# A change to a kernel

A Trainium2 kernel in raw Bass. Each change is traced through the code before it is run; then its result is given, and at the end why.

## The inputs

From the reference program:

~~~python
kernel_name = 'mk_prb_d1_jaxref_r4_5be171'
~~~

The reference program's inputs, by name, type and shape:

~~~text
L0_attn_x: float32 [8, 512, 256]
L0_attn_WQ: float32 [256, 256]
L0_attn_WK: float32 [256, 256]
L0_attn_WV: float32 [256, 256]
L0_attn_WO: float32 [256, 256]
L0_ffn_Wq: float32 [16, 256, 64]
L0_ffn_Wk: float32 [16, 256, 64]
L0_ffn_Wv: float32 [16, 8, 256, 64]
L0_ffn_Wo: float32 [16, 8, 64, 256]
L0_ffn_Wsel_v: float32 [16, 8, 256]
L0_ffn_Wsel_o: float32 [16, 8, 256]
L0_ffn_ln1_g: float32 [256]
L0_ffn_ln1_b: float32 [256]
L0_ffn_ln2_g: float32 [256]
L0_ffn_ln2_b: float32 [256]
L0_ffn_W1: float32 [256, 1024]
L0_ffn_b1: float32 [1024]
L0_ffn_W2: float32 [1024, 256]
L0_ffn_b2: float32 [256]
~~~

## The kernel

This version passes the check below. Parts that the changes do not touch are left out, as marked.

~~~python
from contextlib import ExitStack
import concourse.bass as bass
from concourse import mybir
B, S, D = 8, 512, 256
H = 16
CA = D // H
P, E = 64, 8
F = 1024
NROT = 32
HALF = NROT // 2
EPS = 1e-5
NP = 128
TT = S // NP
KC = D // NP
FC = F // NP
HP = H // 2
# ... lines 17 to 20 left out
STK = 6 * CA
STRIP = 2 * CA
BIG = 1e30
SIG_ONE = 17.4
PAIRS = B * HP
SLOTS = 8
UNITS = 2 * SLOTS
PRO, FIRST, INNER, LAST, TAIL = range(5)
# ... lines 29 to 65 left out
        return kind in (INNER, LAST, TAIL)
    if job[0] in AHEAD:
        return kind in (PRO, FIRST, INNER)
    return kind in (FIRST, INNER, LAST)
# ... lines 70 to 79 left out
def w_at(kind, it, job):
    i = W_BASE[kind] + W_JOBS[kind].index(job)
    return i % 2, it * (NW // 2) + i // 2, it * NW + i
# ... lines 83 to 88 left out
        if kind in (FIRST, INNER, LAST):
# ... lines 90 to 101 left out
def build(nc, x, wqk, wv, wo, w_out, w1, w2, b1, rows, ident, ident_h, mask, rope, rank, out):
# ... lines 103 to 111 left out
    with ExitStack() as ctx:
        def sb(name, shape, dt=f32):
            return ctx.enter_context(nc.sbuf_tensor(name, shape, dt))
        def sem(name):
            return ctx.enter_context(nc.semaphore(name))
        ident_sb = sb("ident_sb", [NP, NP])
# ... lines 118 to 121 left out
        b1_sb = sb("b1_sb", [NP, FC])
        zero_hb = sb("zero_hb", [NP, S], bf16)
        primer = sb("primer", [1, 8])
        wq_st = sb("wq_st", [NP, KC * NPROJ])
        st = sb("st", [NP, 2, 2 * S])
        wq_h = sb("wq_h", [NP, KC, NPROJ], f32r)
        wq_l = sb("wq_l", [NP, KC, NPROJ], f32r)
        wv_h = sb("wv_h", [NP, 2, KC, S], f32r)
        wv_l = sb("wv_l", [NP, 2, KC, S], f32r)
        wo_h = sb("wo_h", [NP, E, D], f32r)
        wo_l = sb("wo_l", [NP, E, D], f32r)
        xx = sb("xx", [NP, 2, 2, KC, S // 2], f32r)
# ... lines 134 to 137 left out
        go = sb("go", [NP, E, S])
# ... lines 139 to 143 left out
        q_h = sb("q_h", [NP, S], f32r)
        q_l = sb("q_l", [NP, S], f32r)
        k_h = sb("k_h", [NP, S], f32r)
        k_l = sb("k_l", [NP, S], f32r)
# ... lines 148 to 156 left out
        probs = sb("probs", [NP, 2, 2, S])
# ... lines 158 to 161 left out
        u_h = sb("u_h", [NP, 2, S], f32r)
        u_l = sb("u_l", [NP, 2, S], f32r)
        a_out = sb("a_out", [4 * STRIP, S])
# ... lines 165 to 169 left out
        best = sb("best", [NP, TT * 4])
        rest = rot[:, 0].rearrange("q t g c -> q g t c")
        pe8 = pt_e[:].rearrange("q j t s -> q (j t) s")
        pc8 = pt_c[:].rearrange("q j t s -> q (j t) s")
        def rows_view(ap):
            return ap.rearrange("q a (c n) -> q (a c) n", n=D)
        x_sb = [rows_view(pc8[:, 2 * i:2 * i + 2]) for i in range(2)]
        xn = [rows_view(pc8[:, 4 + 2 * i:6 + 2 * i]) for i in range(2)]
# ... lines 178 to 190 stand in the diff
        scale = oo[:, 1]
# ... lines 192 to 198 stand in the diff
        tbank = bank[4:6]
        wbank = bank[6:8]
        consts_in = sem("consts_in")
        zeroed = sem("zeroed")
        xa_in = [sem("xa_in0"), sem("xa_in1")]
        wq_in = sem("wq_in")
        st_in = [sem("st_in0"), sem("st_in1")]
        wsplit_step = sem("wsplit_step")
        wq_split = sem("wq_split")
        wv_split = [sem("wv_split0"), sem("wv_split1")]
        wo_split = [sem("wo_split0"), sem("wo_split1")]
        norm_step = sem("norm_step")
# ... lines 211 to 225 left out
        w_full = sem("w_full")
# ... lines 227 to 244 left out
        u_ready = sem("u_ready")
        uh_done = sem("uh_done")
        ul_done = sem("ul_done")
        o_done = sem("o_done")
        y_free = sem("y_free")
        a_stored = sem("a_stored")
        den_in = sem("den_in")
        rden_made = sem("rden_made")
        rden_out = sem("rden_out")
# ... lines 254 to 259 stand in the diff
        s1_ready = sem("s1_ready")
        acc_ready = sem("acc_ready")
        resid_ready = sem("resid_ready")
        fin_step = sem("fin_step")
        fin_ready = sem("fin_ready")
        out_stored = sem("out_stored")
        cbank = {"w0": bank[6], "w1": bank[7], "y0": bank[2], "y1": bank[3],
                 "f0": bank[4], "f1": bank[5], "z0": bank[0], "z1": bank[1]}
        def s1T_at(b):
            return max(0, 2 * b - 1)
        def wo_at(b):
            return 2 * b + 2 if b < B - 1 else 2 * b + 1
        block = ctx.enter_context(nc.Block())
        @block.sync
        def _(sp):
            for dst, src in ((ident_sb[:], ident), (ident_hb[:], ident_h), (mask_sb[:], mask), (rope_sb[:], rope),
                             (rank_sb[:], rank), (b1_sb[:], b1)):
# ... lines 277 to 279 left out
            def load_wv(p, j):
                sp.dma_start(st[:, j], wv[bass.ds(p, 1), :, j].rearrange("o q c -> (o q) c")).then_inc(st_in[j], 16)
            def load_wo(p, j):
                sp.dma_start(st[:, j], wo[bass.ds(p, 1), :, j].rearrange("o q c -> (o q) c")).then_inc(st_in[j], 16)
# ... lines 284 to 305 left out
            def load_x(b, half):
                sp.dma_start(xx.bitcast(f32)[:, half].rearrange("q l k c -> q (l k c)"), xs_d[bass.ds(b, 1), half].rearrange("o q c -> (o q) c")).then_inc(x_in[half], 16)
# ... lines 308 to 322 left out
            def v_full(kind, it, i):
                sp.wait_ge(w_full, w_at(kind, it, ("V", i))[2] + 1)
# ... lines 325 to 328 left out
            def load_scale(it):
                sp.wait_ge(rden_stored, it * 64 + 64)
                for j in range(2):
                    sp.dma_start(scale[j * P:(j + 1) * P, :], scale_d[j].rearrange("t a c -> (t a c)").unsqueeze(0).to_broadcast([P, S])).then_inc(scale_in, 16)
            def body(p, b, kind, before=None, after=None, weights=False, more=False):
                it = p * B + b
                if weights:
                    sp.wait_ge(wq_split, p + 1)
                    load_wq(p + 1)
                    for j in range(2):
                        sp.wait_ge(wo_split[j], p + 1)
                        load_wv(p + 1, j)
                if before is not None:
                    store_a(*before, kind, it)
                    sp.wait_ge(u_ready, it * E - E // 2)
# ... lines 344 to 356 left out
                if before is not None:
                    sp.wait_ge(u_ready, it * E)
# ... lines 359 to 367 left out
            def middle(p):
                with sp.Fori(1, B - 2) as b:
                    body(p, b, INNER, before=(p, b - 1), after=(p, b + 2))
            def ends(p):
                body(p, B - 2, INNER, before=(p, B - 3), after=(p + 1, 0), weights=True)
                body(p, B - 1, INNER, before=(p, B - 2), after=(p + 1, 1), more=True)
            body(0, 0, FIRST, after=(0, 2))
            middle(0)
            ends(0)
            with sp.Fori(1, HP - 1) as p:
                body(p, 0, INNER, before=(p - 1, B - 1), after=(p, 2))
                middle(p)
# ... lines 380 to 387 stand in the diff
            sp.wait_ge(v_ready, 8 * PAIRS)
            sp.dma_start(w_out_sb, w_out).then_inc(c_in, 16)
            store_a(HP - 1, B - 1, TAIL, PAIRS - 1)
# ... lines 391 to 403 stand in the diff
                        sp.dma_start((aT, aT_late)[g][:, k], a_d[b, g, k * HP // 2:(k + 1) * HP // 2, :, 0:CA, :].rearrange("p j c s -> (p j) c s")).then_inc(aT_in, 16)
                    sp.dma_start(rden_b[:, k], rden_d[b, k * HP:(k + 1) * HP].unsqueeze(1).to_broadcast([HP, CA, S])).then_inc(aT_in, 16)
            sp.wait_ge(rden_made, 1)
            sp.dma_start(rden_d.rearrange("b h s -> (b h) s"), rden_all).then_inc(rden_out, 16)
            sp.wait_ge(rden_out, 16)
            sp.wait_ge(ul_done, E * PAIRS)
            sp.wait_ge(o_done, E * PAIRS)
            load_aT(0)
            for b in range(B):
                if b + 1 < B:
                    sp.wait_ge(c_full["w1"], wo_at(b) + 1)
                    load_aT(b + 1)
                sp.wait_ge(fin_ready, b + 1)
                sp.dma_start(out_v[b], fin).then_inc(out_stored, 16)
                if b + 2 < B:
                    load = sp.dma_start(x_c[b % 2], x_v[b + 2])
                    load.then_inc(xc_in[b % 2], 16)
            sp.wait_ge(out_stored, B * 16)
        @block.gpsimd
        def _(pool):
            nc.gpsimd.memset(zero_hb[:], 0.0).then_inc(zeroed, 1)
# ... lines 425 to 428 left out
            def halves(high, low, src, zeros, step, done):
                nc.gpsimd.tensor_tensor(high, src, zeros, ALU.add).then_inc(wsplit_step, 1)
                pool.wait_ge(wsplit_step, step)
                nc.gpsimd.tensor_tensor(low, src, high.bitcast(f32), ALU.subtract).then_inc(done, 1)
            def split_wq(p):
                pool.wait_ge(wq_in, 16 * p + 16)
                halves(wq_h[:], wq_l[:], wq_st[:].rearrange("q (k n) -> q k n", k=KC),
                       zero_hb[:, None, 0:NPROJ].to_broadcast([NP, KC, NPROJ]), 5 * p + 1, wq_split)
            def split_wv(p, j):
                pool.wait_ge(st_in[j], 32 * p + 16)
                halves(wv_h[:, j], wv_l[:, j], st[:, j].rearrange("q (k n) -> q k n", k=KC),
                       zero_hb[:, None, :].to_broadcast([NP, KC, S]), 5 * p + 2 + j, wv_split[j])
            def split_wo(p, j):
                pool.wait_ge(st_in[j], 32 * p + 32)
                es = slice(j * E // 2, (j + 1) * E // 2)
# ... lines 444 to 449 stand in the diff
                    low = nc.gpsimd.tensor_tensor(x_low[b % 2][k], y_sb[:, b, k], x_high[b % 2][k].bitcast(f32), ALU.subtract)
                low.then_inc(xl_ready, 1)
            early = {0: lambda: split_wq(0), 1: lambda: split_wv(0, 0), 2: lambda: split_wv(0, 1),
                     3: lambda: split_wo(0, 0), 4: lambda: split_wo(0, 1)}
            for b in range(B):
                split_x(b)
                if b in early:
                    early[b]()
            def body(kind, it, p=None, wv_next=False, wo_now=False):
# ... lines 459 to 461 left out
                def proj_done():
                    for t in (TT - 2, TT - 1):
                        at, prior, _ = w_at(kind, it, ("P", t))
# ... lines 465 to 468 left out
                def do(job):
                    name, e = job
                    if name == "VC":
                        if kind != FIRST:
                            pool.wait_ge(w_full, w_at(kind, it, ("AT", 0))[2] + 1)
                        pool.wait_ge(v_ready, it * 8 + 8)
                        nc.gpsimd.tensor_tensor(v_sb[:].rearrange("q t j c -> q (t j c)"), v_next[:].rearrange("q t j c -> q (t j c)"), zero_hb[:], ALU.add).then_inc(vc_ready, 1)
                    elif name == "UL":
                        of = it - 1 if kind != TAIL else it
                        pool.wait_ge(uh_done, of * E + e + 1)
                        nc.gpsimd.tensor_tensor(u_l[:, e % 2], uf[:, e % 2], u_h.bitcast(f32)[:, e % 2], ALU.subtract).then_inc(ul_done, 1)
                    elif name == "RP":
# ... lines 481 to 484 left out
                        if e == 0:
                            nc.gpsimd.tensor_tensor(rot[:, 0], a, cos, ALU.mult)
                            nc.gpsimd.tensor_tensor(rot[:, 1], c, sin, ALU.mult)
                        else:
                            nc.gpsimd.tensor_tensor(rot[:, 2], a, sin, ALU.mult)
                            nc.gpsimd.tensor_tensor(rot[:, 3], c, cos, ALU.mult).then_inc(pool_step, 1)
                    elif name == "RS":
                        step(1)
                        nc.gpsimd.tensor_tensor(a, rot[:, 0], rot[:, 1], ALU.subtract)
                        nc.gpsimd.tensor_tensor(c, rot[:, 2], rot[:, 3], ALU.add).then_inc(rope_ready, 1)
                    elif name == "RA":
                        pool.wait_ge(part_high, n * 2 + 1)
                        pool.wait_ge(rope_ready, n + 1)
                        nc.gpsimd.tensor_tensor(rest, src, part[:, :, :, 0, :], ALU.subtract).then_inc(pool_step, 1)
                    elif name == "PC":
                        step(2)
                        pool.wait_ge(part_high, n * 2 + 2)
                        nc.gpsimd.tensor_tensor(part[:, :, :, 2, :], rest, part[:, :, :, 1, :], ALU.subtract).then_inc(pool_step, 1)
                for s in range(SLOTS):
                    for job in fill(kind, POOL_FILL, s):
# ... lines 505 to 510 stand in the diff
                if wo_now:
                    pool.wait_ge(o_done, it * E)
                    split_wo(p, 1)
                if wv_next:
                    for j in range(2):
                        pool.wait_ge(w_full, w_at(kind, it, ("V", 5 + 2 * j))[2] + 1)
                        split_wv(p + 1, j)
            body(PRO, 0)
            body(FIRST, 0)
            with pool.Fori(1, B - 2) as b:
                body(INNER, b)
            body(INNER, B - 2, 0, wv_next=True)
            body(INNER, B - 1)
            with pool.Fori(1, HP - 1) as p:
                body(INNER, p * B, p, wo_now=True)
                with pool.Fori(1, B - 2) as b:
                    body(INNER, p * B + b)
                body(INNER, p * B + (B - 2), p, wv_next=True)
                body(INNER, p * B + (B - 1))
            body(INNER, PAIRS - B, HP - 1, wo_now=True)
            with pool.Fori(1, B - 1) as b:
# ... lines 532 to 550 stand in the diff
            pe.wait_ge(zeroed, 3)
            def turn_in(b):
                pe.wait_ge(xn_ready, b + 1)
                for k in range(KC):
                    i = b % 2 * KC + k
                    if b > 1:
                        pe.wait_ge(a_free[i], b // 2)
                    for t in range(TT):
                        mm = nc.tensor.transpose(bank[i][:, t * NP:(t + 1) * NP], xn[b % 2][:, t, k * NP:(k + 1) * NP], ident_sb[:])
                    mm.then_inc(a_full[i], 1)
# ... lines 561 to 564 left out
            def three(out, chunks):
                n = 0
                for lh, ll, rh, rl in chunks:
                    for lhs, rhs in ((lh, rh), (lh, rl), (ll, rh)):
                        n += 1
                        last = nc.tensor.matmul(out, lhs, rhs, start=n == 1, stop=n == 3 * len(chunks))
                return last
            def scores(s, n, first=False, low_ready=lambda i: None):
# ... lines 573 to 576 left out
                if s % 2 == 0:
                    for i, (q, k) in enumerate(((q_h, k_h), (q_l, k_h), (q_h, k_l))):
                        if i > 0:
                            low_ready(i - 1)
                        for j in range(2):
                            rows_j = slice(j * P, (j + 1) * P)
                            mm = nc.tensor.matmul(sbank[j][:], q[rows_j, qs], k[rows_j, :], start=i == 0, stop=i == 2)
                            if i == 2:
                                mm.then_inc(s_full, 1)
# ... lines 586 to 589 left out
            def body(kind, it):
# ... lines 591 to 601 left out
                def turn(s):
                    for j in range(2):
                        o = t_bank(j, ("turn", s))
                        pe.wait_ge(exp_done, it * UNITS + 2 * s + j + 1)
                        for c in range(TT if s % 2 == 0 else s // 2 + 1):
                            mm = nc.tensor.transpose(o[:, c * NP:(c + 1) * NP], probs[:, s % 2, j, c * NP:(c + 1) * NP], ident_sb[:])
# ... lines 608 to 623 left out
                def turn_heads(i):
                    o = w_bank(("QK", i))
                    pe.wait_ge(rope_ready, n + 1)
                    for t in range(TT):
                        mm = nc.tensor.transpose(o[:, t * NP:(t + 1) * NP], raw[:, t, i * NP:(i + 1) * NP], ident_sb[:])
                    mm.then_inc(w_full, 1)
                def turn_stack(i):
                    o = t_bank(i, ("ST", i))
                    pe.wait_ge(stack_ready, n + 1)
                    for g in range(2):
                        for t in range(TT):
                            mm = nc.tensor.transpose(o.bitcast(bf16)[0:STK, (g * TT + t) * NP:(g * TT + t + 1) * NP],
# ... lines 636 to 643 left out
                def attend():
# ... lines 645 to 647 left out
                    for k in range(TT):
                        for j in range(2):
                            mm = nc.tensor.matmul(o[j * P:(j + 1) * P, :], v_sb[:, k, j, :], pt_e[:, j, k, :], start=k == 0, stop=k == TT - 1)
                    mm.then_inc(w_full, 1)
                def attend_causal():
# ... lines 653 to 655 left out
                    for ks in ((0, 1), (3, 2)):
                        for g, k in enumerate(ks):
                            for j in range(2):
                                c = slice((2 * g + j) * STRIP, (2 * g + j + 1) * STRIP)
                                mm = nc.tensor.matmul(o[c, k * NP:S], va[:, k, j, :], pt_c[:, j, k, k * NP:S], start=k < 2, stop=k > 1, skip_group_check=True)
                    mm.then_inc(w_full, 1)
                def mix(e):
# ... lines 663 to 668 left out
                    for i in range(KC):
                        c = slice(i * NP, (i + 1) * NP)
                        for k, (w, u) in enumerate(((wo_h, u_h), (wo_h, u_l), (wo_l, u_h))):
                            mm = nc.tensor.matmul(ybank[i][:], w[:, e, c], u[:, e % 2], start=e == 0 and k == 0, stop=e == E - 1 and k == 2,
                                                  skip_group_check=True)
# ... lines 674 to 696 left out
                def stack_turned():
                    for i in range(2):
                        if kind == FIRST:
                            pe.wait_ge(t_free[i], t_at(PRO, 0, i, ("ST", i)) + 1)
                        elif kind == INNER or kind == LAST:
                            pe.wait_ge(t_free[i], t_at(INNER, it, i, ("ST", i)) + 1 - NT[i])
# ... lines 703 to 724 left out
            pe.wait_ge(y_free, PAIRS + 1)
            pe.wait_ge(exp_done, PAIRS * UNITS)
            for i in range(2):
                at, prior, _ = w_at(TAIL, PAIRS - 1, (("AT", "AC")[i], 0))
                pe.wait_ge(w_free[at], prior + 1)
            for i in range(2):
                pe.wait_ge(t_free[i], t_at(LAST, PAIRS - 1, i, ("turn", 7)) + 1)
            def c_bank(name, at):
                if at > 0:
                    pe.wait_ge(c_free[name], at)
                return cbank[name]
            def turn_y(b):
                for i in range(2):
                    o = c_bank(f"y{i}", b)
                    for t in (2 * i, 2 * i + 1):
                        for k in range(KC):
                            mm = nc.tensor.transpose(o[:, (t % 2) * D + k * NP:(t % 2) * D + (k + 1) * NP], y_sb[:, b, k, t * NP:(t + 1) * NP], ident_sb[:])
                    mm.then_inc(c_full[f"y{i}"], 1)
            def turn_s1(b):
                pe.wait_ge(s1_ready, b + 1)
                for k in range(KC):
                    o = c_bank(f"w{k}", s1T_at(b))
                    for t in range(TT):
                        mm = nc.tensor.transpose(o[:, t * NP:(t + 1) * NP], s1[b % 2][:, t, k * NP:(k + 1) * NP], ident_sb[:])
                    mm.then_inc(c_full[f"w{k}"], 1)
            def hidden(b, f):
                if f == 0:
# ... lines 752 to 760 stand in the diff
                    for t in (2 * i, 2 * i + 1):
                        for k in range(chunks):
                            mm = nc.tensor.matmul(o[:, (t % 2) * D:(t % 2 + 1) * D], lhs[:, k, t * NP:(t + 1) * NP], w[:, k, :], start=k == 0, stop=k == chunks - 1)
# ... lines 764 to 782 stand in the diff
            nc.scalar.activation(primer[:, 0:1], ident_sb[0:1, 0:1], ACT.Copy).then_inc(a_stored, 16)
            def roots(n):
                act.wait_ge(var_ready, n + 1)
                nc.scalar.activation(root[:], var[:], ACT.Sqrt).then_inc(root_ready, 1)
            def turned_in(b):
                if b > 1:
                    act.wait_ge(xs_out[b % 2], 64 * (b // 2))
                for k in range(KC):
                    i = b % 2 * KC + k
                    act.wait_ge(a_full[i], b // 2 + 1)
                    nc.scalar.activation(y_sb[:, b, k, :], bank[i][:], ACT.Copy).then_inc(a_step, 1)
                    act.wait_ge(a_step, KC * b + k + 1)
                    nc.scalar.activation(x_high[b % 2][k], bank[i][:], ACT.Copy).then_inc(a_free[i], 1)
                    act.wait_ge(a_free[i], b // 2 + 1)
                    nc.scalar.activation(primer[:, 1:2], ident_sb[0:1, 0:1], ACT.Copy).then_inc(xh_ready, 1)
            for b in range(B):
                roots(b)
                turned_in(b)
            def exps(s, n):
                qt, w = s // 2, S if s % 2 == 0 else (s // 2 + 1) * NP
                for j in range(2):
                    act.wait_ge(nmax_ready, n * UNITS + 2 * s + j + 1)
                    kw = {"accum_out": den[:, qt, j:j + 1]} if s % 2 == 0 else {}
                    nc.scalar.activation(probs[:, s % 2, j, 0:w], sbank[j][:, 0:w], ACT.Exp, bias=nmax[:, 2 * s + j:2 * s + j + 1], **kw).then_inc(exp_done, 1)
            def body(kind, it):
# ... lines 808 to 814 left out
                def turned(s):
# ... lines 816 to 818 left out
                    for j in range(2):
                        act.wait_ge(t_full[j], t_at(kind, it, j, ("turn", s)) + 1)
                        nc.scalar.activation(dst[:, j, 0:m, qt * NP:(qt + 1) * NP], tbank[j][:, 0:m * NP].rearrange("q (c m) -> q c m", m=NP),
                                             ACT.Copy).then_inc(t_free[j], 1)
                def w_filled(job):
                    at, prior, total = w_at(kind, it, job)
                    act.wait_ge(w_full, total + 1)
                    return wbank[at], w_free[at]
                def do(job):
                    name, i = job
                    if name == "P":
# ... lines 830 to 833 left out
                        nc.scalar.activation(raw[:, i, :], o[:, 0:NPROJ], ACT.Copy).then_inc(free, 1)
# ... lines 835 to 846 left out
                    elif name == "PB":
                        act.wait_ge(pool_step, n * 3 + 2)
                        nc.scalar.activation(part[:, :, :, 1, :], rest, ACT.Copy).then_inc(part_high, 1)
                    elif name == "VN":
                        if kind != PRO:
                            act.wait_ge(va_ready, n)
                        nc.scalar.activation(va_next[:].rearrange("q t j c -> q t (j c)"), raw[:, :, NQK + 4 * CA:NQK + NA], ACT.Copy).then_inc(va_next_ready, 1)
                    elif name == "VA":
                        if kind != FIRST:
                            act.wait_ge(w_full, w_at(kind, it, ("AC", 0))[2] + 1)
                        act.wait_ge(va_next_ready, it + 1)
                        nc.scalar.activation(va[:, :, :, 0:CA], va_next[:], ACT.Copy).then_inc(va_ready, 1)
# ... lines 859 to 864 left out
                    elif name == "SK":
                        nc.scalar.activation(sk[:, :, 0:3, :], pk, ACT.Copy)
                        nc.scalar.activation(sk[:, :, 3:5, :], pk[:, :, 0:2, :], ACT.Copy)
                        nc.scalar.activation(sk[:, :, 5, :], pk[:, :, 0, :], ACT.Copy).then_inc(stack_ready, 1)
                    elif name == "QH":
                        o, _ = w_filled(("QK", i))
                        nc.scalar.activation((q_h, k_h)[i][:], o[:], ACT.Copy, scale=(P ** -0.5, 1.0)[i]).then_inc(qk_high, 1)
                    elif name == "SO":
                        act.wait_ge(t_full[i], t_at(kind, it, i, ("ST", i)) + 1)
                        nc.scalar.activation(stackT[:, 2 * i:2 * i + 2, :], tbank[i].bitcast(bf16)[0:STK, :].rearrange("q (g s) -> q g s", g=2),
                                             ACT.Copy, scale=(CA ** -0.5, 1.0)[i]).then_inc(t_free[i], 1)
                    elif name == "AC":
                        o, free = w_filled(job)
                        act.wait_ge(a_stored, 32 * of + 16)
                        nc.scalar.activation(a_out[:], o[:], ACT.Copy).then_inc(free, 1)
                    else:
                        act.wait_ge(u_ready, of * E + i + 1)
                        act.wait_ge(o_done, of * E + i - 1) if kind == TAIL or i > 1 else None
                        nc.scalar.activation(u_h[:, i % 2], uf[:, i % 2], ACT.Copy).then_inc(uh_done, 1)
# ... lines 884 to 889 left out
                for s in range(SLOTS):
                    if s < SLOTS - 1:
                        exps(s + 1, it)
                    elif kind != LAST:
                        exps(0, n)
                    for job in fill(kind, ACT_FILL, s):
                        do(job)
                    turned(s)
            body(PRO, 0)
            body(FIRST, 0)
            with act.Fori(1, PAIRS - 1) as it:
                body(INNER, it)
            body(LAST, PAIRS - 1)
            body(TAIL, PAIRS - 1)
# ... lines 904 to 923 stand in the diff
            dve.wait_ge(zeroed, 3)
            nc.vector.memset(primer[:, 2:3], 0.0).then_inc(y_free, 1)
            nc.vector.memset(rden[:], 0.0)
            nb = 0
            def made(ins):
                nonlocal nb
                nb += 1
                ins.then_inc(norm_step, 1)
                dve.wait_ge(norm_step, nb)
            def normalize(dst, src, n):
                for t in range(TT):
                    last = nc.vector.bn_stats(stats[:, t, :], src(t))
                made(last)
                for t in range(TT):
                    last = nc.vector.bn_aggr(mv[:, t, :], stats[:, t, :])
                made(last)
                nc.vector.tensor_scalar(var[:], mv[:, :, 1], EPS, None, ALU.add).then_inc(var_ready, 1)
                dve.wait_ge(root_ready, n + 1)
                made(nc.vector.reciprocal(rstd[:], root[:]))
                made(nc.vector.tensor_tensor(root[:], var[:], rstd[:], ALU.mult))
                made(nc.vector.tensor_tensor(root[:], root[:], rstd[:], ALU.mult))
                made(nc.vector.tensor_scalar(root[:], root[:], -0.5, 1.5, ALU.mult, ALU.add))
                made(nc.vector.tensor_tensor(rstd[:], rstd[:], root[:], ALU.mult))
                for t in range(TT):
                    last = nc.vector.tensor_scalar(dst[:, t, :], src(t), mv[:, t, 0:1], rstd[:, t:t + 1], ALU.subtract, ALU.mult)
                return last
            def norm_in(b):
                dve.wait_ge(xa_in[b % 2], 16 * (b // 2) + 16)
                if b > 1:
                    dve.wait_ge(a_full[b % 2 * KC + 1], b // 2)
                normalize(xn[b % 2], lambda t: x_sb[b % 2][:, t, :], b).then_inc(xn_ready, 1)
# ... lines 955 to 963 left out
            def body(kind, it):
                n = it + 1 if kind != PRO else 0
                of = it if kind == TAIL else it - 1
                def w_filled(job):
                    at, prior, total = w_at(kind, it, job)
                    dve.wait_ge(w_full, total + 1)
                    return wbank[at], w_free[at], prior + 1
                def v_gate(i):
# ... lines 972 to 978 left out
                    nc.vector.tensor_tensor(m, o[:].rearrange("q (c e) -> q c e", e=E), g, ALU.mult).then_inc(free, 1)
# ... lines 980 to 1020 left out
                def do(job):
# ... lines 1022 to 1026 left out
                    elif name == "QL":
                        o, free, _ = w_filled(("QK", i))
                        dve.wait_ge(qk_high, 2 * n + i + 1)
                        if i == 0:
                            last = nc.vector.scalar_tensor_tensor(q_l[:], o[:], P ** -0.5, q_h.bitcast(f32)[:], ALU.mult, ALU.subtract)
                        else:
                            last = nc.vector.tensor_tensor(k_l[:], o[:], k_h.bitcast(f32)[:], ALU.subtract)
                        last.then_inc(free, 1)
# ... lines 1035 to 1041 left out
                    elif name == "ON":
                        o, free, count = w_filled(("AT", 0))
                        dve.wait_ge(scale_in, 32 * of + 32)
                        nc.vector.tensor_tensor(oo[:, 0], o[:], scale, ALU.mult).then_inc(free, 1)
                        dve.wait_ge(free, count)
                    elif name == "U":
                        if i % 4 == 0:
                            dve.wait_ge(go_in[i // 4], 32 * of + 32)
                        if i > 1 or kind == TAIL:
                            dve.wait_ge(ul_done, of * E + i - 1)
                        nc.vector.tensor_tensor(uf[:, i % 2], oo[:, 0], go[:, i], ALU.mult).then_inc(u_ready, 1)
                    else:
                        dve.wait_ge(o_done, of * E + E)
                        b = (it + 7) & 7 if kind == INNER else of % B
                        for k in range(KC):
                            y = y_sb[:, bass.ds(b, 1), k, :].rearrange("q o s -> q (o s)")
                            last = nc.vector.tensor_tensor(y, ybank[k][:], y, ALU.add)
                        last.then_inc(y_free, 1)
# ... lines 1060 to 1065 left out
                for s in range(SLOTS):
                    if s < SLOTS - 1:
                        row_max(s + 1, it)
                    elif kind != LAST:
# ... lines 1070 to 1072 left out
            body(PRO, 0)
            body(FIRST, 0)
            with dve.Fori(1, PAIRS - 1) as it:
                body(INNER, it)
            body(LAST, PAIRS - 1)
            body(TAIL, PAIRS - 1)
            def row(i):
                return rows_sb[:, i:i + 1, :].to_broadcast([NP, TT, D])
# ... lines 1081 to 1125 stand in the diff
    import concourse.bacc as bacc
    from concourse import mybir as mb
    from concourse.bass_utils import run_bass_kernel_spmd
    a = {k: np.asarray(v) for k, v in inputs.items()}
    def chunks(w):
        return np.ascontiguousarray(w.reshape(-1, NP, w.shape[1]).transpose(1, 0, 2))
    f = "L0_ffn_"
    cols = []
    for h in range(0, H, 2):
        cols.append(np.concatenate(
            [a[f + "Wq"][h], a[f + "Wq"][h + 1], a[f + "Wk"][h], a[f + "Wk"][h + 1]]
            + [a["L0_attn_" + w][:, h * CA:(h + 2) * CA] for w in ("WQ", "WK", "WV")]
            + [a[f + w][h:h + 2].reshape(2 * E, D).T for w in ("Wsel_v", "Wsel_o")], axis=1))
    wqk = np.stack([chunks(c).reshape(NP, KC * NPROJ) for c in cols])
    wv = a[f + "Wv"].reshape(HP, 2, E, KC, NP, P).transpose(0, 4, 1, 3, 5, 2).reshape(HP, NP, 2, KC * P * E)
    wo = a[f + "Wo"].reshape(HP, 2, E, P, D).transpose(0, 1, 3, 2, 4).reshape(HP, NP, 2, E // 2 * D)
    rows = np.stack([a[f + n] for n in ("ln1_g", "ln1_b", "ln2_g", "ln2_b", "b2")])
    rows = np.ascontiguousarray(np.broadcast_to(rows, (NP, 5, D)))
# ... lines 1144 to 1162 left out
~~~

## The check

Each version is built for the chip and then run in the instruction-level simulator with its race detector on. The run must end, and the outputs must be finite and agree with the reference within bounds. A version can fail by a data race, a semaphore race, a deadlock, NaN or inf, wrong values, a read of memory that it has not written, or a refusal by the build. The simulator fills memory that was never written with NaN and refuses most reads of bytes that still belong to an earlier tile.

## Change 1, to the kernel above

~~~diff
--- before.py
+++ after.py
@@ -178,13 +178,19 @@
         x_high = [(q_h[:], k_h[:]), (u_h[:, 0], u_h[:, 1])]
         x_low = [(q_l[:], k_l[:]), (u_l[:, 0], u_l[:, 1])]
         level, one, two, odds = (vm[:, i // 2, i % 2 * (S // 2):i % 2 * (S // 2) + TT * NG].rearrange("q (t n) -> q t n", t=TT) for i in range(4))
-        w1_sb = go[:, 0:4].rearrange("q (k a) s -> q k (a s)", k=KC)
-        w2_sb = go[:, 4:8].rearrange("q a (c n) -> q (a c) n", n=D)
-        hT = pe8
+        w1_h, w1_l = (w[:].rearrange("q j k s -> q j (k s)") for w in (wv_h, wv_l))
+        w2_h, w2_l = wo_h, wo_l
+        w2_rows = st[:].rearrange("q j (e d) -> q (j e) d", d=D)
+        HT = 4
+        hT_h = xx[:].rearrange("q l m k c -> q (l m k c)").rearrange("q (f s) -> q f s", f=HT)
+        hT_l = [q_h, q_l, k_h, k_l]
+        hT = [go[:, 2], go[:, 3]]
+        zT = go[:, 0:KC]
         x_c = x_sb
-        s1 = [rows_view(probs[:, 0]), rows_view(pc8[:, 4:6])]
-        s1T = probs[:, 1]
-        acc = rows_view(pc8[:, 6:8])
+        s1 = [rows_view(probs[:, 0]), rows_view(pc8[:, 4:6]), rows_view(probs[:, 1])]
+        s1T_h, s1T_l = u_h, u_l
+        acc = [rows_view(pc8[:, 6:8]), rows_view(go[:, 4:6])]
+        den_all, rden_all = go[:, 6:8], a_out[:]
         aT = uf
         aT_late = rot[:].rearrange("q a t g c -> q (a t g c)").rearrange("q (k s) -> q k s", k=KC)
         rden_b = oo
@@ -192,7 +198,6 @@
         rows_sb = raw[:].rearrange("q t n -> q (t n)")[:, 0:5 * D].rearrange("q (r n) -> q r n", n=D)
         w_out_sb = vm[:, 0].rearrange("q (k n) -> q k n", k=KC)
         fin = st[:, 0].rearrange("q (t n) -> q t n", t=TT)
-        den_all, rden_all = st[:, 1].rearrange("q (g s) -> q g s", g=2), st[:, 0, 0:S]
         bank = [ctx.enter_context(nc.psum_tensor(f"bank{i}", [NP, S], f32)) for i in range(8)]
         ybank = bank[0:2]
         sbank = bank[2:4]
@@ -254,6 +259,13 @@
         c_in = sem("c_in")
         xc_in = [sem("xc_in0"), sem("xc_in1")]
         aT_in = sem("aT_in")
+        w1_in = sem("w1_in")
+        w2_in = sem("w2_in")
+        w1_split = sem("w1_split")
+        w2_split = sem("w2_split")
+        s1T_high = sem("s1T_high")
+        hT_low = sem("hT_low")
+        f_done = sem("f_done")
         aT_ready = sem("aT_ready")
         c_full = {n: sem("c_full_" + n) for n in ("w0", "w1", "y0", "y1", "f0", "f1", "z0", "z1")}
         c_free = {n: sem("c_free_" + n) for n in ("w0", "w1", "y0", "y1", "f0", "f1", "z0", "z1")}
@@ -380,8 +392,13 @@
                 ends(p)
             body(HP - 1, 0, INNER, before=(HP - 2, B - 1), after=(HP - 1, 2))
             middle(HP - 1)
+            for j in range(2):
+                sp.wait_ge(wo_split[j], HP)
+            sp.dma_start(st[:], w1).then_inc(w1_in, 16)
             body(HP - 1, B - 2, INNER, before=(HP - 1, B - 3))
             body(HP - 1, B - 1, LAST, before=(HP - 1, B - 2))
+            sp.wait_ge(w1_split, 2)
+            sp.dma_start(st[:], w2.rearrange("q e d -> q (e d)").rearrange("q (j n) -> q j n", j=2)).then_inc(w2_in, 16)
             sp.wait_ge(stack_ready, PAIRS)
             sp.wait_ge(qk_high, 2 * PAIRS)
             sp.dma_start(rows_sb, rows).then_inc(c_in, 16)
@@ -391,13 +408,9 @@
             for b in range(2):
                 sp.dma_start(x_c[b], x_v[b]).then_inc(xc_in[b], 16)
             sp.wait_ge(a_stored, 32 * PAIRS + 16)
-            for j in range(2):
-                sp.wait_ge(wo_split[j], HP)
+            sp.wait_ge(u_ready, E * PAIRS)
             for g in range(2):
                 sp.dma_start(den_all[:, g], a_d[:, g, :, :, CA, :].rearrange("b p j s -> b (p j) s")).then_inc(den_in, 16)
-            sp.wait_ge(u_ready, E * PAIRS)
-            sp.dma_start(w1_sb, w1).then_inc(c_in, 16)
-            sp.dma_start(w2_sb, w2).then_inc(c_in, 16)
             def load_aT(b):
                 for k in range(KC):
                     for g in range(2):
@@ -444,6 +457,17 @@
                 halves(wo_h[:, es].rearrange("q (a e) d -> q a (e d)", a=2), wo_l[:, es].rearrange("q (a e) d -> q a (e d)", a=2),
                        st[:, j].rearrange("q (a n) -> q a n", a=2),
                        zero_hb[:, None, :].to_broadcast([NP, 2, S]), 5 * p + 4 + j, wo_split[j])
+            def split_w1(j):
+                pool.wait_ge(w1_in, 16)
+                pool.wait_ge(w_full, w_at(INNER, PAIRS - 2, ("V", 7))[2] + 1)
+                halves(w1_h[:, j].rearrange("q (k n) -> q k n", k=2), w1_l[:, j].rearrange("q (k n) -> q k n", k=2), st[:, j].rearrange("q (k n) -> q k n", k=2),
+                       zero_hb[:, None, :].to_broadcast([NP, 2, S]), 5 * HP + 1 + j, w1_split)
+            def split_w2(j):
+                pool.wait_ge(w2_in, 16)
+                pool.wait_ge(o_done, E * PAIRS)
+                fs = slice(j * FC // 2, (j + 1) * FC // 2)
+                halves(w2_h[:, fs].rearrange("q (a e) d -> q a (e d)", a=2), w2_l[:, fs].rearrange("q (a e) d -> q a (e d)", a=2),
+                       w2_rows[:, fs].rearrange("q (a e) d -> q a (e d)", a=2), zero_hb[:, None, :].to_broadcast([NP, 2, S]), 5 * HP + 3 + j, w2_split)
             def split_x(b):
                 for k in range(KC):
                     pool.wait_ge(xh_ready, KC * b + k + 1)
@@ -505,6 +529,8 @@
                         do(job)
                     if wv_next and s == SLOTS - 2:
                         split_wq(p + 1)
+                    if kind == LAST and s in (SLOTS - 4, SLOTS - 2):
+                        split_w1((s - SLOTS + 4) // 2)
                     if wo_now and s == SLOTS - 2:
                         pool.wait_ge(o_done, (it - 1) * E + E // 2)
                         split_wo(p, 0)
@@ -532,19 +558,30 @@
                 body(INNER, b + (PAIRS - B))
             body(LAST, PAIRS - 1)
             body(TAIL, PAIRS - 1)
-            pool.wait_ge(c_in, 64)
-            for b in range(B):
+            for j in range(2):
+                split_w2(j)
+            pool.wait_ge(c_in, 32)
+            def low_of_hidden(b, f):
+                pool.wait_ge(c_free[f"f{f % 2}"], b * (FC // 2) + f // 2 + 1)
+                nc.gpsimd.tensor_tensor(hT_l[f % HT][:], hT[f % 2], hT_h.bitcast(f32)[:, f % HT, :], ALU.subtract).then_inc(hT_low, 1)
+            def finish(b):
                 pool.wait_ge(acc_ready, b + 1)
-                nc.gpsimd.tensor_tensor(acc, acc, rows_sb[:, 2:3, :].to_broadcast([NP, TT, D]), ALU.mult).then_inc(fin_step, 1)
+                nc.gpsimd.tensor_tensor(acc[b % 2], acc[b % 2], rows_sb[:, 2:3, :].to_broadcast([NP, TT, D]), ALU.mult).then_inc(fin_step, 1)
                 pool.wait_ge(fin_step, 2 * b + 1)
-                nc.gpsimd.tensor_tensor(acc, acc, rows_sb[:, 3:4, :].to_broadcast([NP, TT, D]), ALU.add).then_inc(fin_step, 1)
+                nc.gpsimd.tensor_tensor(acc[b % 2], acc[b % 2], rows_sb[:, 3:4, :].to_broadcast([NP, TT, D]), ALU.add).then_inc(fin_step, 1)
                 pool.wait_ge(fin_step, 2 * b + 2)
                 pool.wait_ge(resid_ready, b + 1)
                 if b > 0:
                     pool.wait_ge(out_stored, 16 * b)
                 else:
                     pool.wait_ge(rden_out, 16)
-                nc.gpsimd.tensor_tensor(fin, acc, x_c[b % 2], ALU.add).then_inc(fin_ready, 1)
+                nc.gpsimd.tensor_tensor(fin, acc[b % 2], x_c[b % 2], ALU.add).then_inc(fin_ready, 1)
+            for b in range(B):
+                for f in range(FC):
+                    low_of_hidden(b, f)
+                if b > 0:
+                    finish(b - 1)
+            finish(B - 1)
         @block.tensor
         def _(pe):
             pe.wait_ge(consts_in, 6 * 16)
@@ -752,9 +789,26 @@
                     for k in range(KC):
                         pe.wait_ge(c_free[f"w{k}"], s1T_at(b) + 1)
                 o = c_bank(f"f{f % 2}", b * (FC // 2) + f // 2)
-                for k in range(KC):
-                    mm = nc.tensor.matmul(o[:], w1_sb[:, k, f * NP:(f + 1) * NP], s1T[:, k, :], start=k == 0, stop=k == KC - 1)
-                mm.then_inc(c_full[f"f{f % 2}"], 1)
+                c = slice(f * NP, (f + 1) * NP)
+                three(o[:], [(w1_h[:, k, c], w1_l[:, k, c], s1T_h[:, k, :], s1T_l[:, k, :]) for k in range(KC)]).then_inc(c_full[f"f{f % 2}"], 1)
+            def ffn_out(b, f):
+                if f == 0:
+                    for i in range(2):
+                        c_bank(f"z{i}", 2 * b)
+                pe.wait_ge(hT_low, b * FC + f + 1)
+                for i in range(2):
+                    c = slice(i * NP, (i + 1) * NP)
+                    for n, (w, h) in enumerate(((w2_h, hT_h[:, f % HT]), (w2_l, hT_h[:, f % HT]), (w2_h, hT_l[f % HT][:]))):
+                        mm = nc.tensor.matmul(cbank[f"z{i}"][:], w[:, f, c], h, start=f == 0 and n == 0, stop=f == FC - 1 and n == 2, skip_group_check=True)
+                mm.then_inc(f_done, 1)
+            def turn_z(b):
+                for i in range(2):
+                    pe.wait_ge(c_free[f"z{i}"], 2 * b + 1)
+                for i in range(2):
+                    for t in (2 * i, 2 * i + 1):
+                        for k in range(KC):
+                            mm = nc.tensor.transpose(cbank[f"z{i}"][:, (t % 2) * D + k * NP:(t % 2) * D + (k + 1) * NP], zT[:, k, t * NP:(t + 1) * NP], ident_sb[:])
+                    mm.then_inc(c_full[f"z{i}"], 1)
             def rows_of(name, at, lhs, w, chunks):
                 for i in range(2):
                     o = c_bank(f"{name}{i}", at)
@@ -764,19 +818,27 @@
                     mm.then_inc(c_full[f"{name}{i}"], 1)
             turn_y(0)
             turn_s1(0)
-            pe.wait_ge(c_in, 64)
+            pe.wait_ge(w1_split, 2)
             for b in range(B):
-                if b + 1 < B:
-                    turn_y(b + 1)
                 for f in range(FC):
                     hidden(b, f)
+                    if f == 0 and b > 0:
+                        turn_z(b - 1)
+                    if f == 1 and b + 1 < B:
+                        turn_y(b + 1)
+                    if f > 1:
+                        if b == 0 and f == 2:
+                            pe.wait_ge(w2_split, 2)
+                        ffn_out(b, f - 2)
                 if b + 1 < B:
                     turn_s1(b + 1)
-                for i in range(2):
-                    pe.wait_ge(c_free[f"f{i}"], (b + 1) * (FC // 2))
-                rows_of("z", b, hT, w2_sb, FC)
+                ffn_out(b, FC - 2)
+                if b == 0:
+                    pe.wait_ge(c_in, 32)
                 pe.wait_ge(aT_ready, b + 1)
                 rows_of("w", wo_at(b), aT, w_out_sb, KC)
+                ffn_out(b, FC - 1)
+            turn_z(B - 1)
         @block.scalar
         def _(act):
             act.wait_ge(consts_in, 6 * 16)
@@ -904,20 +966,31 @@
             def s1_out(b):
                 for k in range(KC):
                     act.wait_ge(c_full[f"w{k}"], s1T_at(b) + 1)
-                    nc.scalar.activation(s1T[:, k, :], cbank[f"w{k}"][:], ACT.Copy).then_inc(c_free[f"w{k}"], 1)
-            roots(B)
+                    nc.scalar.activation(s1T_h[:, k, :], cbank[f"w{k}"][:], ACT.Copy).then_inc(s1T_high, 1)
+            n_root = B
+            roots(n_root)
             s1_out(0)
             for b in range(B):
                 for f in range(FC):
-                    if f == FC // 2 and b + 1 < B:
-                        roots(B + 2 * b + 1)
-                    if f == 0 and b > 0:
-                        act.wait_ge(c_full["z1"], b)
+                    if f == 2 and b + 1 < B:
+                        n_root += 1
+                        roots(n_root)
                     act.wait_ge(c_full[f"f{f % 2}"], b * (FC // 2) + f // 2 + 1)
-                    nc.scalar.activation(hT[:, f, :], cbank[f"f{f % 2}"][:], ACT.Relu, bias=b1_sb[:, f:f + 1]).then_inc(c_free[f"f{f % 2}"], 1)
+                    if b > 0 or f >= HT:
+                        act.wait_ge(f_done, b * FC + f - HT + 1)
+                    nc.scalar.activation(hT_h[:, f % HT, :], cbank[f"f{f % 2}"][:], ACT.Relu, bias=b1_sb[:, f:f + 1])
+                    if b > 0 or f > 1:
+                        act.wait_ge(hT_low, b * FC + f - 1)
+                    nc.scalar.activation(hT[f % 2], cbank[f"f{f % 2}"][:], ACT.Relu, bias=b1_sb[:, f:f + 1]).then_inc(c_free[f"f{f % 2}"], 1)
                 if b + 1 < B:
                     s1_out(b + 1)
-                roots(B + 2 * b + (2 if b + 1 < B else 1))
+                if b > 0:
+                    n_root += 1
+                    roots(n_root)
+                act.wait_ge(f_done, b * FC + FC)
+                for k in range(KC):
+                    nc.scalar.activation(zT[:, k, :], cbank[f"z{k}"][:], ACT.Copy).then_inc(c_free[f"z{k}"], 1)
+            roots(n_root + 1)
         @block.vector
         def _(dve):
             dve.wait_ge(consts_in, 6 * 16)
@@ -1081,45 +1154,64 @@
             def first_norm(b, n):
                 for i in range(2):
                     dve.wait_ge(c_full[f"y{i}"], b + 1)
-                if b > 1:
-                    dve.wait_ge(acc_ready, b - 1)
-                last = normalize(s1[b % 2], lambda t: cbank[f"y{t // 2}"][:, (t % 2) * D:(t % 2 + 1) * D], n)
+                last = normalize(s1[b % 3], lambda t: cbank[f"y{t // 2}"][:, (t % 2) * D:(t % 2 + 1) * D], n)
                 made(last)
                 for i in range(2):
                     nc.vector.memset(primer[:, 3 + i:4 + i], 0.0).then_inc(c_free[f"y{i}"], 1)
-                made(nc.vector.tensor_tensor(s1[b % 2], s1[b % 2], row(0), ALU.mult))
-                nc.vector.tensor_tensor(s1[b % 2], s1[b % 2], row(1), ALU.add).then_inc(s1_ready, 1)
+                made(nc.vector.tensor_tensor(s1[b % 3], s1[b % 3], row(0), ALU.mult))
+                nc.vector.tensor_tensor(s1[b % 3], s1[b % 3], row(1), ALU.add).then_inc(s1_ready, 1)
+            def low_of_s1(b):
+                for k in range(KC):
+                    dve.wait_ge(s1T_high, KC * b + k + 1)
+                    nc.vector.tensor_tensor(s1T_l[:, k, :], cbank[f"w{k}"][:], s1T_h.bitcast(f32)[:, k, :], ALU.subtract).then_inc(c_free[f"w{k}"], 1)
             def with_bias(b):
                 dve.wait_ge(s1_ready, b + 1)
                 for k in range(KC):
                     dve.wait_ge(c_full[f"w{k}"], s1T_at(b) + 1)
-                made(nc.vector.tensor_tensor(s1[b % 2], s1[b % 2], row(4), ALU.add))
+                made(nc.vector.tensor_tensor(s1[b % 3], s1[b % 3], row(4), ALU.add))
+            def scale_aT(b):
+                dve.wait_ge(aT_in, 96 * b + 96)
+                made(nc.vector.tensor_tensor(aT[:, :, NP:S], aT[:, :, NP:S], aT_late[:, :, NP:S], ALU.add))
+                nc.vector.tensor_tensor(aT[:], aT[:], rden_b[:], ALU.mult).then_inc(aT_ready, 1)
+            def add_ffn(b):
+                if b > 1:
+                    dve.wait_ge(fin_ready, b - 1)
+                for i in range(2):
+                    dve.wait_ge(c_full[f"z{i}"], b + 1)
+                    made(nc.vector.tensor_tensor(acc[b % 2][:, 2 * i:2 * i + 2, :], cbank[f"z{i}"][:].rearrange("q (t d) -> q t d", t=2), s1[b % 3][:, 2 * i:2 * i + 2, :], ALU.add))
+                    nc.vector.memset(primer[:, 5:6], 0.0).then_inc(c_free[f"z{i}"], 1)
+            def second_norm(b, n):
+                normalize(acc[b % 2], lambda t: acc[b % 2][:, t, :], n).then_inc(acc_ready, 1)
+            def resid(b):
+                dve.wait_ge(xc_in[b % 2], 16 * (b // 2) + 16)
+                for i in range(2):
+                    dve.wait_ge(c_full[f"w{i}"], wo_at(b) + 1)
+                    nc.vector.tensor_tensor(x_c[b % 2][:, 2 * i:2 * i + 2, :], cbank[f"w{i}"][:].rearrange("q (t d) -> q t d", t=2), x_c[b % 2][:, 2 * i:2 * i + 2, :], ALU.add).then_inc(c_free[f"w{i}"], 1)
+                dve.wait_ge(c_free["w1"], wo_at(b) + 1)
+                nc.vector.memset(primer[:, 6:7], 0.0).then_inc(resid_ready, 1)
             dve.wait_ge(c_in, 32)
             dve.wait_ge(den_in, 32)
             made(nc.vector.tensor_tensor(den_all[:, 0, NP:S], den_all[:, 0, NP:S], den_all[:, 1, NP:S], ALU.add))
             nc.vector.reciprocal(rden_all, den_all[:, 0]).then_inc(rden_made, 1)
-            first_norm(0, B)
+            n_norm = B
+            first_norm(0, n_norm)
+            low_of_s1(0)
             for b in range(B):
+                if b > 0:
+                    add_ffn(b - 1)
                 if b + 1 < B:
-                    first_norm(b + 1, B + 2 * b + 1)
+                    n_norm += 1
+                    first_norm(b + 1, n_norm)
                 with_bias(b)
-                dve.wait_ge(aT_in, 96 * b + 96)
-                made(nc.vector.tensor_tensor(aT[:, :, NP:S], aT[:, :, NP:S], aT_late[:, :, NP:S], ALU.add))
-                nc.vector.tensor_tensor(aT[:], aT[:], rden_b[:], ALU.mult).then_inc(aT_ready, 1)
+                scale_aT(b)
+                if b + 1 < B:
+                    low_of_s1(b + 1)
                 if b > 0:
-                    dve.wait_ge(fin_ready, b)
-                for i in range(2):
-                    dve.wait_ge(c_full[f"z{i}"], b + 1)
-                    made(nc.vector.tensor_tensor(acc[:, 2 * i:2 * i + 2, :], cbank[f"z{i}"][:].rearrange("q (t d) -> q t d", t=2), s1[b % 2][:, 2 * i:2 * i + 2, :], ALU.add))
-                    nc.vector.memset(primer[:, 5:6], 0.0).then_inc(c_free[f"z{i}"], 1)
-                normalize(acc, lambda t: acc[:, t, :], B + 2 * b + (2 if b + 1 < B else 1)).then_inc(acc_ready, 1)
-                dve.wait_ge(xc_in[b % 2], 16 * (b // 2) + 16)
-                for i in range(2):
-                    dve.wait_ge(c_full[f"w{i}"], wo_at(b) + 1)
-                    last = nc.vector.tensor_tensor(x_c[b % 2][:, 2 * i:2 * i + 2, :], cbank[f"w{i}"][:].rearrange("q (t d) -> q t d", t=2), x_c[b % 2][:, 2 * i:2 * i + 2, :], ALU.add)
-                    last.then_inc(c_free[f"w{i}"], 1)
-                dve.wait_ge(c_free["w1"], wo_at(b) + 1)
-                nc.vector.memset(primer[:, 6:7], 0.0).then_inc(resid_ready, 1)
+                    n_norm += 1
+                    second_norm(b - 1, n_norm)
+                resid(b)
+            add_ffn(B - 1)
+            second_norm(B - 1, n_norm + 1)
 def kernel(**inputs):
     import ml_dtypes
     import numpy as np
~~~

### Trace

**1. Hunks in order.**
- Views: w1 halves on `wv_h`/`wv_l`, w2 halves on `wo_h`/`wo_l`, `hT_h` on `xx`, `hT_l` on `q_h,q_l,k_h,k_l`, `hT` and `zT` on `go`. `s1` goes from two buffers to three, `acc` from one to two. `den_all` moves to `go[:, 6:8]`, `rden_all` to `a_out`.
- Seven new semaphores.
- sync: w1 is loaded early into `st`, and w2 after `w1_split`.
- gpsimd: `split_w1`, `split_w2`, `low_of_hidden`; `finish` runs one batch late.
- tensor: `hidden` uses three products; `ffn_out`, `turn_z` and a new loop.
- scalar: `s1T_h`, two Relu writes, `zT`, `n_root`.
- vector: `s1[b % 3]`, `low_of_s1`, and the loop pipelined.

**2. Weight staging.** Could w1 land in `st` while wo is still read? The load waits `wo_split[j]` at HP=8, the last wo split, and no later wv load exists for p=8. `split_w1` overwrites `wv_h` after `("V", 7)` of it=62. That job projects pair 63, the last one. Step counts run to 5*7+5=40 before, so 41, 42 for w1 and 43, 44 for w2 fit. The w2 load waits `w1_split` 2, and `split_w2` waits `o_done` 512 before writing `wo_h`. Closed.

**3. Shapes and operands.** `xx` holds 2*2*2*256=2048 words, so `hT_h` is [128,4,512]. `w1_h` is [128,2,1024]; `w2_h` is [128,8,256]. `a_out` is [128,512], which fits `rden_all`. The go slots are zT 0:2, hT 2 and 3, acc[1] 4:6, den 6:8, all disjoint. GpSimd touches only SBUF here. The Trainium skill says GpSimd cannot access PSUM, and `low_of_hidden` reads `hT[f % 2]`, an SBUF copy, instead of the f bank. Each DVE subtract has one PSUM input. Legal.

**4. Hidden ring.** ACT writes `hT_h[:, f % 4]` after `f_done` >= 8b+f-3, so the batch four back has been consumed. It writes `hT[f % 2]` after `hT_low` >= 8b+f-1, so the low half two back is done. At b=0, f=4 the wait is `f_done` 1, from `ffn_out(0,0)` issued at PE f=2. Pool writes `hT_l` after `c_free` f, which follows that ACT wait. No overlap.

**5. z banks.** Two increments per batch: ACT's zT copy gives 2b+1, DVE's `add_ffn` gives 2b+2. `turn_z(b)` waits 2b+1 and `ffn_out(b+1,0)` waits 2b+2. The increments are chained through PE, so each wait has one meaning. Ordered.

**6. w banks.** The sequence is s1T at 0, 1, 3, ..., 13 and wo at 2, 4, ..., 14, 15. DVE frees in the same order: `low_of_s1(0)`, `low_of_s1(1)`, `resid(0)`, `low_of_s1(2)`. `hidden(b,0)` waits `s1T_at(b) + 1`, so both halves of s1T exist. `low_of_s1` reads the bank only after `s1T_high`, so ACT has left it. Holds.

**7. Deadlock and root numbering.** DVE uses 8, 9, then (10, 11), ..., (20, 21), 22, 23; ACT uses 8, 9 at f=2, 10 at f=2 and 11 at the end, through 22 and `roots(23)`. They match. For b=1, `add_ffn(0)` needs `turn_z(0)`, issued after `hidden(1,0)`, which needs zT after `f_done` 8. `ffn_out(0,7)` needs `aT_ready` 1 and `low_of_s1(1)`, both from DVE trip 0. There is no cycle. sync loads aT for b+1 before waiting on `fin_ready`, so that chain moves too.

**8. Three s1 buffers: does every reader use index b % 3?** DVE writes `s1[b % 3]` in `first_norm` and `with_bias`, and reads it in `add_ffn`. The tensor reader is `turn_s1`:
`nc.tensor.transpose(o[:, t * NP:(t + 1) * NP], s1[b % 2][:, t, k * NP:(k + 1) * NP], ident_sb[:])`.
It sits above `hidden` and before the hunk at old line 752, so no hunk alters it. The indices are:
- b=0: 0 and 0. b=1: 1 and 1.
- b=2: written 2, read 0. b=3: written 0, read 1.
- b=4: written 1, read 0. b=5: written 2, read 1.
- b=6: 0 and 0. b=7: 1 and 1.

Batches 2 to 5 therefore feed the FFN with another batch's rows. Batch 2 transposes batch 0's normalised rows plus b2. The values are finite and wrong.

**9. Is the misdirected read also unordered with a write?** For `turn_s1(2)` on s1[0], the last writer `with_bias(0)` precedes the third `s1_ready` increment. The next writer, `first_norm(3)`, follows `add_ffn(1)`, which waits on `turn_z(1)`, issued after this read. So that read is ordered. `turn_s1(3)` on s1[1] is ordered likewise, with writers `with_bias(1)` before and `first_norm(4)` after.

For `turn_s1(4)` on s1[0], PE waits `s1_ready` >= 5, raised by `first_norm(4)` in DVE trip 3. DVE then runs `with_bias(3)`, which writes `s1[3 % 3]` = s1[0]. Its waits are `s1_ready` 4 and `c_full` w >= `s1T_at(3) + 1` = 6, while `turn_s1(4)` itself makes count 8. Nothing holds the write until after the read.

Nor does the read wait for the write. `c_bank("w0", 7)` is met by `resid(2)` in trip 2. DVE's first signal after the write that PE waits on is `aT_ready`, and that wait comes after `turn_s1(4)` in PE order. The ACT and pool chains into `ffn_out(3, ...)` carry no DVE signal later than var_ready of `first_norm(4)`, which precedes `with_bias(3)`. The two accesses are unordered. `turn_s1(5)` on s1[1] against `with_bias(4)` repeats it.

**10. Remaining places.** `acc[b % 2]` is reused after `fin_ready` b-1. `fin` in `st[:, 0]` is written by pool after its wait for `wsplit_step` 44 in `split_w2(1)`, which covers its own w2 reads of `st[:, 0]`. `x_c` reload follows `fin_ready`. `c_in` at 32 covers rows and w_out. These stand.

**11. Weighing.** The stale `s1[b % 2]` causes two faults. Values are wrong for batches 2 to 5 on every schedule, but that shows only when outputs are compared. The unordered DVE write and PE read of s1[0] arises at b=3/4, during the run, and lacks any ordering wait on every schedule. With the race detector on, the race should be met first. If the detector counts only accesses overlapping in time, wrong values follow instead. The forecast is failure by data race.

Verdict before the run: it fails with a data race (chance of passing: 3 in 100).

### Result

The version failed with a data race.

~~~text
RaceCondition: Single-core race (core 0)
READ(probs) without proper synchronization with prior op WRITE(probs) which is DVE instruction #4493, but this READ is only synchronized with DVE instructions through #4492.
Prior Instruction I-6745 : DVE TensorTensor wait:S[c_full_w1]>=6 out=[dt.float32@probs_set:[[2048, 128], [1, 1024]]] in=[dt.float32@probs_set:[[2048, 128], [1, 1024]], dt.float32@raw_set+1024:[[1536, 128], [0, 4], [1, 256]]] op=AluOpType.add  update:S[norm_step]++1
Current Instruction I-3930 :  PE Matmult wait:S[c_free_w0]>=7 out=[dt.float32@bank6_set:[[512, 128], [1, 128]]] in=[dt.float32@ident_sb_set:[[128, 128], [1, 128]], dt.float32@probs_set:[[2048, 128], [1, 128]]] start_tensor_calc=True stop_tensor_calc=True is_transpose=True tile_size=(128, 128) tile_position=(0, 0) 
~~~

## Trying a fix

Step 8 names the line and step 9 the pair: I-3930 is `turn_s1(4)` transposing `probs[:, 0]` through the old `s1[b % 2]`, with `c_free_w0` >= 7; I-6745 is `with_bias(3)` adding row 4 there, with `c_full_w1` >= 6. The reader has to use the writers' index.

~~~diff
--- before.py
+++ after.py
@@ -783,5 +783,5 @@
                     o = c_bank(f"w{k}", s1T_at(b))
                     for t in range(TT):
-                        mm = nc.tensor.transpose(o[:, t * NP:(t + 1) * NP], s1[b % 2][:, t, k * NP:(k + 1) * NP], ident_sb[:])
+                        mm = nc.tensor.transpose(o[:, t * NP:(t + 1) * NP], s1[b % 3][:, t, k * NP:(k + 1) * NP], ident_sb[:])
                     mm.then_inc(c_full[f"w{k}"], 1)
             def hidden(b, f):
~~~

With `b % 3`, `turn_s1(b)` reads what `first_norm(b)` wrote before `s1_ready` b+1, and `with_bias(b)` writes it only after `c_full` of that transpose. `first_norm(b + 3)` comes later still on DVE. Batches 2 to 5 also get their own rows. No semaphore count or space total changes. The rest of the new tail, recounted for w, z, root and hidden-ring order, holds; a fault behind left-out lines remains the main risk. Chance of passing: 88 in 100.

The patched version passed the check.

The run confirms that the patched version passes the whole check; it was not run on a chip. The patch cures the fault: `turn_s1` now takes the slot of its own batch, and no wait was added. It gives up no overlap and no part of the change. The printed code shows no other `s1` index left at `b % 2`. The single hunk is the whole patch, so the run tests it alone.

## Why change 1 failed

The rule that decides the case is that engines are ordered only by semaphores; it is in the Trainium skill's architecture page. In the first passing kernel all users of `s1` took `b % 2`, so `with_bias(3)` wrote `s1[1]` while `turn_s1(4)` read `s1[0]`. A chip would be harmed too: besides the race, the code feeds batches 2 to 5 another batch's rows whatever the timing (not run).

The trace in hindsight. The forecast was right. Steps 8 and 9 decided it, and both hold: the first found the stale index, the second the unordered pair.

One word of step 4 is wrong, though its conclusion stands: `f_done` counts hidden chunks, so its wait covers the chunk four back, not the batch four back.

On step 11's doubt whether the detector needs accesses that overlap in time, the message speaks only of missing synchronization; whether these two also overlapped in time is not printed. The failing run stopped before any values were compared. The same repaired index removes the wrong rows, and the `turn_s1(5)` pair of step 9 as well. Step 10 closed its places briefly; the patched version supports them in the simulator only.

To carry over. When a change lengthens a buffer rotation, list every reader and writer on every engine, unchanged lines outside the hunks included, and check that each uses the new modulus. Then check, for the slot that a reader really takes, that every write by another engine is ordered either before the read or after it.
